# A change to a kernel

A Trainium2 kernel in raw Bass. Each change is traced through the code before it is run; then its result is given, and at the end why.

## The inputs

From the reference program:

~~~python
kernel_name = 'mk_gnn_preln_d1_gnn_r8_954763'
_drawn_inputs = setup_inputs
def setup_inputs(seed: int=0):
    np.random.seed(seed)
    _w = jnp.asarray
    def _rec_inputs():
        import jax
        import jax.numpy as jnp
        _gk = jax.random.key(seed)
        x = -0.000202 + 1 * jax.random.normal(jax.random.fold_in(_gk, 1), (12500, 128), jnp.float32)
        src = jax.random.randint(jax.random.fold_in(_gk, 2), (400000,), 0, 12500, jnp.int32)
        dst = jax.random.randint(jax.random.fold_in(_gk, 3), (400000,), 0, 12500, jnp.int32)
        _o = jnp.argsort(dst, stable=True)
        src = src[_o]
        dst = dst[_o]
        return (x, src, dst)
    x, src, dst = _rec_inputs()
    def _L0_gnn_setup():
        import jax, jax.numpy as jnp
        import numpy as np
        N_NODES = 6250
        N_EDGES = 100000
        DIM = 128
        BN_EPS = 1e-05
        key = jax.random.key(seed)
        ks = jax.random.split(key, 12)
        d = DIM
        s = 1.0 / np.sqrt(d)
        x = jax.random.normal(ks[0], (N_NODES, d), dtype=jnp.float32)
        edge_index = jax.random.randint(ks[1], (2, N_EDGES), 0, N_NODES, dtype=jnp.int64)
        W_msg = jax.random.uniform(ks[2], (d, d), jnp.float32, -s, s)
        b_msg = jax.random.uniform(ks[3], (d,), jnp.float32, -s, s)
        sa = 1.0 / np.sqrt(2 * d)
        W_att = jax.random.uniform(ks[4], (2 * d, 1), jnp.float32, -sa, sa)
        b_att = jax.random.uniform(ks[5], (1,), jnp.float32, -sa, sa)
        W_ih = jax.random.uniform(ks[6], (3 * d, d), jnp.float32, -s, s)
        b_ih = jax.random.uniform(ks[7], (3 * d,), jnp.float32, -s, s)
        W_hh = jax.random.uniform(ks[8], (3 * d, d), jnp.float32, -s, s)
        b_hh = jax.random.uniform(ks[9], (3 * d,), jnp.float32, -s, s)
        gamma = jnp.ones((d,), jnp.float32)
        beta = jnp.zeros((d,), jnp.float32)
        return {'x': x, 'edge_index': edge_index, 'W_msg': W_msg, 'b_msg': b_msg, 'W_att': W_att, 'b_att': b_att, 'W_ih': W_ih, 'b_ih': b_ih, 'W_hh': W_hh, 'b_hh': b_hh, 'gamma': gamma, 'beta': beta}
    _L0_gnn_all = _L0_gnn_setup()
    _L0_gnn_in = {k: v for k, v in _L0_gnn_all.items() if k in ('W_msg', 'b_msg', 'W_att', 'b_att', 'W_ih', 'b_ih', 'W_hh', 'b_hh', 'gamma', 'beta')}
    del _L0_gnn_all
    return {'x': x, 'src': src, 'dst': dst, 'L0_gnn_W_msg': _L0_gnn_in['W_msg'], 'L0_gnn_b_msg': _L0_gnn_in['b_msg'], 'L0_gnn_W_att': _L0_gnn_in['W_att'], 'L0_gnn_b_att': _L0_gnn_in['b_att'], 'L0_gnn_W_ih': _L0_gnn_in['W_ih'], 'L0_gnn_b_ih': _L0_gnn_in['b_ih'], 'L0_gnn_W_hh': _L0_gnn_in['W_hh'], 'L0_gnn_b_hh': _L0_gnn_in['b_hh'], 'L0_gnn_gamma': _L0_gnn_in['gamma'], 'L0_gnn_beta': _L0_gnn_in['beta']}
def setup_inputs(seed=0):
    import zlib
    import numpy as np
    out = dict(_drawn_inputs(seed))
    spreads = {'L0_gnn_gamma': (1.0, 0.2), 'L0_gnn_beta': (0.0, 0.1)}
    factors = {'L0_gnn_b_ih': 4.688, 'L0_gnn_b_hh': 4.889}
    for name, (base, spread) in spreads.items():
        noise = np.random.default_rng([zlib.crc32(name.encode()), seed]).standard_normal(out[name].shape)
        drawn = base * np.exp(spread * noise) if base else spread * noise
        out[name] = jnp.asarray(drawn.astype(out[name].dtype))
    for name, factor in factors.items():
        out[name] = (out[name] * factor).astype(out[name].dtype)
    return out
~~~

## The kernel

This version passes the check below. Parts that the changes do not touch are left out, as marked.

~~~python
from contextlib import ExitStack
import concourse.bass as bass
from concourse import mybir
F32 = mybir.dt.float32
BF16 = mybir.dt.bfloat16
I32 = mybir.dt.int32
U32 = mybir.dt.uint32
ALU = mybir.AluOpType
ACT = mybir.ActivationFunctionType
AX_X = mybir.AxisListType.X
ENGINE = mybir.EngineType
P = 128
CHUNK = 512
TPC = CHUNK // P
EPS = 1e-5
BLOCKS = 51
UNITS = BLOCKS + 1
STEPS_U = 40
SET = 40
GROUP = 10
GROUPS_S = SET // GROUP
SPARSE = 1520
SETS = SPARSE // SET
GROUPS = SPARSE // GROUP
LAST_TILES = 10
WIN = 64
PAIR = 2
PAIRS_B = P // PAIR
BATCH = 8
BEATS = PAIRS_B // BATCH
PER_BEAT = STEPS_U // BEATS
PARTS = 36
PARTS_AT = 3
DENSE_AT = 7
SET_LAG = 2
GRU_AT = (2, 10, 18, 26, 33)
RZ_AT = (8, 16, 23, 32, 39)
U_AT = (10, 18, 25, 34, 40)
N_AT = (13, 21, 28, 37, 43)
NEW_AT = (15, 23, 30, 39, 45)
NEW_BACK_AT = 22
ROWS_RING = 10
GATES_RING = 8
GATES_EARLY = 8
ZEROED = 384
STEP = 128
BOUNDED = "node ids: 0 to the number of nodes by their definition, then held at the first dense node"
def first_tile(u):
    return (SPARSE - LAST_TILES) * u // BLOCKS if u <= BLOCKS else SPARSE
def tiles_before(u, s):
    n = first_tile(u + 1) - first_tile(u)
    return first_tile(u) + (min(s, n) if u == BLOCKS else s * n // STEPS_U)
def tile_at(u, s):
    t = tiles_before(u, s)
    return t if tiles_before(u, s + 1) > t else None
def groups_before(u, s):
    if u == BLOCKS and s > LAST_TILES + SET_LAG:
        return GROUPS
    return GROUPS_S * (max(0, tiles_before(u, s) - SET_LAG) // SET)
def scattered_at(t):
    k, i = t // SET, t % SET
    if k == 0 or i > 3:
        return (t,)
    return ((), (), (t - 2, t - 1), (t - 1, t))[i]
def groups_needed(j):
    return min(GROUPS, 16 * (j // 5) + (6, 9, 12, 15, 18)[j % 5])
def gru_jobs(steps):
    jobs, at, gathered = [], {}, 0
    for u in range(UNITS):
        for slot, s in enumerate(GRU_AT):
            if slot in ((4,) if u == BLOCKS else (1, 3)):
                continue
            ready = sum(1 for j in range(gathered, steps) if groups_needed(j) <= groups_before(u, s))
            if slot == 0 and u >= 2:
                job = ("dense", u - 2)
            elif slot and ready >= (2 if slot == 2 and u < BLOCKS else 1):
                job = ("gather", gathered)
                gathered += 1
            else:
                continue
            at[u, slot] = len(jobs)
            jobs.append(job)
    jobs.append(("dense", BLOCKS - 1))
    jobs += [("gather", j) for j in range(gathered, steps)]
    return jobs, at
def dense_at(u, s):
    return (u + 1, s - DENSE_AT) if s >= DENSE_AT else (u, s + STEPS_U - DENSE_AT)
def slices_of(part, total):
    return range(part * total // PARTS, (part + 1) * total // PARTS)
def up(n, m):
    return -(-n // m) * m
def tiles_of(width):
    return [(j, min(P, width - j * P)) for j in range(-(-width // P))]
def wait_reuse(engine, semaphore, times):
    if not (isinstance(times, int) and times <= 0):
        engine.wait_ge(semaphore, times)
def gnn_program(nc, x, src, dst, W_msg, b_msg, W_att, b_att, W_ih, b_ih, W_hh, b_hh, gamma, beta, out):
    NODES, D = x.shape
    EDGES = src.shape[0]
    assert D == P and EDGES % P == 0
    TILES = EDGES // P
    ROW = D + 1
    WIDE = D + 2
    HI = -(-NODES // P)
    CHUNKS = -(-NODES // CHUNK)
    LAST = NODES - (CHUNKS - 1) * CHUNK
    D0 = NODES - BLOCKS * P
    GEDGES = GROUP * P
    GROWS = GROUPS // 2
    STEPS = -(-D0 // STEP)
    LAST_STEP = D0 - (STEPS - 1) * STEP
    KEYS = 2 * HI
    QCOLS = -(-BLOCKS * PAIRS_B // P)
    QHALF = -(-QCOLS // 2)
    HALVES = (range(0, QHALF), range(QHALF, QCOLS))
    TURNS = -(-QHALF // 4)
    TURNED = 12 + 2 * TURNS
    ALL_TURNED = TURNED + 2 * TURNS
    QTILES = QCOLS * P
    COARSE = next(r for r in range(P, 0, -1) if TILES % r == 0)
    FINE = TILES // COARSE
    JOBS, JOB_AT = gru_jobs(STEPS)
    B_FIRST = up(D0 + P, CHUNK) // P
# ... lines 124 to 128 left out
    table = nc.dram_tensor("node_table", (NODES, ROW), F32, kind="Internal").ap()
    hT_dram = nc.dram_tensor("hT_spill", (P, NODES), F32, kind="Internal").ap()
    b_dram = nc.dram_tensor("dst_scores", (HI * P,), F32, kind="Internal").ap()
    idx_dram = nc.dram_tensor("sparse_src", (P, SPARSE), U32, kind="Internal").ap()
    rel_dram = nc.dram_tensor("sparse_dst", (P, SPARSE), F32, kind="Internal").ap()
    lo_dram = nc.dram_tensor("dense_lo", (P, QTILES), BF16, kind="Internal").ap()
    key_dram = nc.dram_tensor("dense_key", (P, 2 * QTILES), BF16, kind="Internal").ap()
    hn_dram = nc.dram_tensor("dense_new", (P, BLOCKS * P), F32, kind="Internal").ap()
    slow_agg = nc.dram_tensor("slow_agg", (NODES, D), F32, kind="Internal").ap()
    b_row = b_dram.rearrange("(o n) -> o n", o=1)
    b_col = b_dram.rearrange("(n o) -> n o", o=1)
    def width_of(c):
        return LAST if c == CHUNKS - 1 else CHUNK
    with ExitStack() as ctx:
        def sb(name, shape, dt=F32):
            return ctx.enter_context(nc.sbuf_tensor(name, shape, dt))
        def sem(name):
            return ctx.enter_context(nc.semaphore(name))
        def sems(name, n):
            return [sem(f"{name}{i}") for i in range(n)]
        AGG_W = up(D0 + WIN, 4)
        A_W = HI * P
        A1_AT, A0_AT = AGG_W, AGG_W + A_W
        M_AT = A0_AT + A_W
        big = sb("big", [P, M_AT + HI * WIDE])
        def part(at, width, rows=P):
            return big[0:rows, at:at + width]
        agg = part(0, AGG_W)
        LN_AT, KEY_AT = (A0_AT, A1_AT) if BLOCKS % 2 else (A1_AT, A0_AT)
# ... lines 158 to 160 left out
        def place(width, rows=P):
            spot[0] += width
            return part(spot[0] - width, width, rows)
# ... lines 164 to 203 left out
        X_AT = up(NODES, P)
        x_again = part(X_AT, HI * P).rearrange("p (t d) -> p t d", d=P)
        X_EARLY = (A0_AT - X_AT) // CHUNK
        X_DMAS = CHUNKS - 1 + len(tiles_of(LAST))
# ... lines 208 to 223 left out
        s_h = place(P)
        ones_end = place(P)
        ident_end = place(P)
        small = sb("small", [P, 12])
        eps, b_rz, gamma_c, beta_c = small[:, 0:1], small[:, 1:3], small[:, 3:4], small[:, 4:5]
        bad_row, bn_mv, bn = small[:, 5:6], small[:, 6:8], small[:, 8:12]
        ones = sb("ones", [P, P])[:, :]
        ident = sb("ident", [P, P])[:, :]
        lane = sb("lane", [P, WIN])
        lane_lo = sb("lane_lo", [P, P, 2], BF16)
        lane_key = sb("lane_key", [P, KEYS], BF16)
        gates = sb("gates", [P, 6, P])
        b_gates = sb("b_gates", [P, 6])
        group_at = sb("group_at", [1, GROUPS], I32)
        bad = sb("bad", [P, 6])
        bad_all = sb("bad_all", [1, 1], I32)
        set_idx = sb("set_idx", [P, 2, SET], U32)
        set_rel = sb("set_rel", [P, 2, SET])
        set_lo = sb("set_lo", [P, 2, PAIRS_B], BF16)
        set_key = sb("set_key", [P, 2, 2 * PAIRS_B], BF16)
        set_score = sb("set_score", [P, 2, P])
        set_win = sb("set_win", [P, 2, GROUPS_S, WIN])
        row_ring = sb("row_ring", [P, ROWS_RING, ROW])
        gate_ring = sb("gate_ring", [P, GATES_RING, WIN])
        lo_hot = sb("lo_hot", [P, 2, BATCH // 2, P, 2], BF16)
        key_hot = sb("key_hot", [P, 2, BATCH, HI, 2], BF16)
        h_blk = sb("h_blk", [P, 2, P])
        n_blk = sb("n_blk", [P, P])
        z_blk = sb("z_blk", [P, P])
        agg_blk = sb("agg_blk", [P, P])
        bn_all = sb("bn_all", [P, BLOCKS + STEPS, 6])
        ps = ctx.enter_context(nc.psum_tensor("ps", [P, 8, 512], F32))
        AM_BANK, SP_BANK, LANE_BANK, GRU_BANK = 4, 5, 6, 7
        def ps_rows(b, j):
            return ps[:, 2 + 2 * b + j // 2, (j % 2) * 256:(j % 2) * 256 + WIDE]
        def ps_pairs(q, j):
            return ps[:, 2 * (q % 2) + j // 2, (j % 2) * 256:(j % 2) * 256 + KEYS].rearrange("p (h w) -> p h w", w=2)
        def ps_quad(q):
            return ps[:, 2 * (q % 2):2 * (q % 2) + 2, :].rearrange("p b (t k) -> p (b t) k", t=2)[:, :, 0:KEYS].rearrange(
                "p t (h w) -> p h t w", w=2)
        def ps_window(g):
            return ps[:, SP_BANK, (g % GROUPS_S) * WIN:(g % GROUPS_S + 1) * WIN]
        ps_lane_lo = ps[:, LANE_BANK, 0:P]
        ps_lane_key = ps[:, LANE_BANK, P:P + HI]
        def turn_bank(e):
            return 6 + e % 2 if e < 11 else e % 2 if e < TURNED else (AM_BANK, GRU_BANK)[e % 2]
        def gru_sums(w):
            return [ps[:, GRU_BANK, g * P:g * P + w] for g in range(4)]
        table_consts = sem("table_consts")
        gru_consts = sem("gru_consts")
        ones_made = sem("ones_made")
        consts_made = sem("consts_made")
# ... lines 276 to 310 left out
        bad_summed = sem("bad_summed")
        bad_known = sem("bad_known")
        bases_made = sem("bases_made")
        b_rz_made = sem("b_rz_made")
        agg_zeroed = sem("agg_zeroed")
        set_loaded = sems("set_loaded", 2)
        keys_loaded = sems("keys_loaded", 2)
        score_loaded = sems("score_loaded", 2)
        lanes_kept = sem("lanes_kept")
        gathered = sems("gathered", ROWS_RING)
        gates_ready = sem("gates_ready")
        masks_ready = sem("masks_ready")
        tiles_summed = sem("tiles_summed")
        groups_added = sem("groups_added")
        hots_ready = sem("hots_ready")
        pairs_built = sem("pairs_built")
        pairs_kept = sem("pairs_kept")
        gates_dense = sem("gates_dense")
        block_parts = sem("block_parts")
# ... lines 330 to 372 left out
        def if_slow(eng, engine):
            eng.wait_ge(bad_known, 1)
            _, (total,) = nc.values_load_multi_w_load_instructions(
                bad_all[0:1, 0:1], engines=[engine], min_val=0, max_val=EDGES,
                skip_runtime_bounds_check_because="a count of windows: 0 to their number")
            register = eng.alloc_register(f"slow_{engine.name}")
            eng.reg_mov(register, total)
            return eng.If_ne(register, 0)
        def group_bases(first, n, engine):
            _, values = nc.values_load_multi_w_load_instructions(
                group_at[0:1, bass.ds(first, n)], engines=[engine], min_val=0, max_val=D0,
                skip_runtime_bounds_check_because=BOUNDED)
            return list(values)
        def set_ready(engine, k):
            engine.wait_ge(set_loaded[k % 2], 16 * (2 + GROUPS_S) * (k // 2 + 1))
        def keys_ready(engine, b):
            engine.wait_ge(keys_loaded[b % 2], 32 * (b // 2 + 1))
        def nodes_of(k):
            kind, i = JOBS[k]
            return (D0 + i * P, P) if kind == "dense" else (i * STEP, min(STEP, D0 - i * STEP))
        def entry_of(k):
            kind, i = JOBS[k]
            return i if kind == "dense" else BLOCKS + i
        def new_at(k):
            kind, i = JOBS[k]
            at, w = nodes_of(k)
            return h_blk[:, k % 2, :] if kind == "dense" and i < BLOCKS - 2 else part(at, w)
        def job_at(u, s, steps):
            for slot, step in enumerate(steps):
                v = u - (step // STEPS_U)
                if s == step % STEPS_U and (v, slot) in JOB_AT:
                    return JOB_AT[v, slot]
            return None
        def all_slow_tiles(eng, slow_tile):
            slow_tile(0, 0)
            slow_tile(0, 1)
            with eng.Fori(1, TILES // 2) as q:
                slow_tile(q, 0)
                slow_tile(q, 1)
            slow_tile(TILES // 2, 0)
        block = ctx.enter_context(nc.Block())
        @block.sync
        def _(sp):
            def load_x(c):
                wait_reuse(sp, z_done, c - 3)
                if width_of(c) == CHUNK:
                    sp.dma_start(xbuf[:, c % 4, :, :], x[c * CHUNK:(c + 1) * CHUNK, :].rearrange("(t p) d -> p t d", p=P)
                                 ).then_inc(x_loaded[c % 4], 16)
                else:
                    for j, n in tiles_of(LAST):
                        sp.dma_start(xbuf[0:n, c % 4, j, :], x[c * CHUNK + j * P:c * CHUNK + j * P + n, :]
                                     ).then_inc(x_loaded[c % 4], 16)
            def store_h(c):
                sp.wait_ge(h_done, c + 1)
                sp.dma_start(hT_dram[:, c * CHUNK:c * CHUNK + width_of(c)], hbuf[:, c % 2, 0:width_of(c)]
                             ).then_inc(h_stored[c % 2], 16)
            def store_rows(c):
                sp.wait_ge(rows_done, c + 1)
                if width_of(c) == CHUNK:
                    sp.dma_start(table[c * CHUNK:(c + 1) * CHUNK, :].rearrange("(t p) d -> p t d", p=P),
                                 m_all[:, c * TPC:(c + 1) * TPC, 0:ROW]).then_inc(table_stored, 16)
                else:
                    for j, n in tiles_of(LAST):
                        sp.dma_start(table[c * CHUNK + j * P:c * CHUNK + j * P + n, :],
                                     m_all[0:n, c * TPC + j, 0:ROW]).then_inc(table_stored, 16)
            def store_scores(half):
                rows = (slice(0, B_FIRST), slice(B_FIRST, HI))[half]
                sp.wait_ge(edges_kept, 11 + half)
                sp.dma_start(b_dram.rearrange("(h p) -> h p", p=P)[rows, :], b_turned[half]
                             ).then_inc(scores_stored[half], 16)
            def store_dense(half):
                q = HALVES[half]
                sp.wait_ge(edges_kept, (TURNED, ALL_TURNED)[half])
                sp.dma_start(lo_dram[:, q[0] * P:(q[-1] + 1) * P], lo_out[half].bitcast(BF16)[:, 0:len(q) * P]
                             ).then_inc(dense_stored[half], 16)
                sp.dma_start(key_dram[:, 2 * q[0] * P:2 * (q[-1] + 1) * P], key_out[half].bitcast(BF16)[:, 0:2 * len(q) * P]
                             ).then_inc(dense_stored[half], 16)
            def load_set(k):
                sp.dma_start(set_idx[:, k % 2, :], idx_dram[:, k * SET:(k + 1) * SET]).then_inc(set_loaded[k % 2], 16)
                sp.dma_start(set_rel[:, k % 2, :], rel_dram[:, k * SET:(k + 1) * SET]).then_inc(set_loaded[k % 2], 16)
                for g, base in enumerate(group_bases(k * GROUPS_S, GROUPS_S, ENGINE.SP)):
                    sp.dma_start(set_win[:, k % 2, g, :], b_row[:, bass.ds(base, WIN)].broadcast_to((P, WIN))
                                 ).then_inc(set_loaded[k % 2], 16)
            def load_keys(b):
                sp.dma_start(set_lo[:, b % 2, :], lo_dram[:, b * PAIRS_B:(b + 1) * PAIRS_B]).then_inc(keys_loaded[b % 2], 16)
                sp.dma_start(set_key[:, b % 2, :], key_dram[:, 2 * b * PAIRS_B:2 * (b + 1) * PAIRS_B]
                             ).then_inc(keys_loaded[b % 2], 16)
            def load_score(b):
                sp.dma_start(set_score[:, b % 2, :], b_row[:, D0 + b * P:D0 + (b + 1) * P].broadcast_to((P, P))
                             ).then_inc(score_loaded[b % 2], 16)
            def load_h(k):
                at, w = nodes_of(k)
                sp.dma_start(h_blk[:, k % 2, 0:w], hT_dram[:, at:at + w]).then_inc(h_loaded[k % 2], 16)
            def after_new(k):
                kind, b = JOBS[k]
                sp.wait_ge(new_done, k + 1)
                if kind == "dense" and b < BLOCKS - 2:
                    sp.dma_start(hn_dram[:, b * P:(b + 1) * P], h_blk[:, k % 2, :]).then_inc(new_stored, 16)
                    sp.wait_ge(new_stored, 16 * (b + 1))
                if k + 2 < len(JOBS):
                    load_h(k + 2)
# ... lines 474 to 516 left out
            def x_rows(c):
                return x[c * CHUNK:(c + 1) * CHUNK, :].rearrange("(p t) d -> p t d", t=TPC)
            def load_x_again(c):
                if width_of(c) == CHUNK:
                    sp.dma_start(x_again[:, c * TPC:(c + 1) * TPC, :], x_rows(c)).then_inc(x_back, 16)
                else:
                    for j, n in tiles_of(LAST):
                        sp.dma_start(x_again[0:n, c * TPC + j, :], x[c * CHUNK + j * P:c * CHUNK + j * P + n, :]
                                     ).then_inc(x_back, 16)
            def free_part(b, end):
                h = -(-(end - (LN_AT, KEY_AT)[b % 2]) // P)
                return next(i for i in range(PARTS) if slices_of(i, HI).stop >= h)
            def x_parts(b, s):
                chunks = range(X_EARLY) if b == BLOCKS - 2 else range(X_EARLY, CHUNKS)
                return [c for c in chunks if free_part(b, X_AT + (c + 1) * CHUNK) + PARTS_AT == s]
            for u in range(UNITS):
# ... lines 533 to 538 left out
                for s in range(STEPS_U):
                    t = tile_at(u, s)
                    if t is not None and t % SET == 0 and t and t // SET + 1 < SETS:
                        sp.wait_ge(tiles_summed, t)
                        load_set(t // SET + 1)
                    k = job_at(u, s, NEW_AT)
                    if k is not None:
                        after_new(k)
                    if u == BLOCKS - 1 and s == NEW_BACK_AT:
                        sp.wait_ge(block_parts, PARTS * (BLOCKS - 2) + free_part(BLOCKS - 2, D0 + (BLOCKS - 2) * P) + 1)
                        sp.dma_start(part(D0 + P, (BLOCKS - 3) * P), hn_dram[:, P:(BLOCKS - 2) * P]).then_inc(new_back, 16)
                    for c in x_parts(u - 1, s) if u >= BLOCKS - 1 else ():
                        sp.wait_ge(block_parts, PARTS * (u - 1) + s - PARTS_AT + 1)
                        load_x_again(c)
                    if u == BLOCKS and s == LAST_TILES + SET_LAG + 1:
                        sp.wait_ge(groups_added, GROUPS)
                        sp.dma_start(part(D0, P), hn_dram[:, 0:P]).then_inc(new_back, 16)
            with if_slow(sp, ENGINE.SP):
                sp.wait_ge(new_back, 32)
                sp.wait_ge(new_done, len(JOBS))
                sp.wait_ge(slow_zeroed, 1)
                for t in range(HI):
                    n = min(P, NODES - t * P)
                    sp.dma_start(slow_agg[t * P:t * P + n, :], s_zero[0:n, :]).then_inc(slow_cleared, 16)
                sp.wait_ge(slow_cleared, 16 * HI)
                def slow_tile(q, par):
                    t = 2 * q + par
                    wait_reuse(sp, slow_scattered[1 - par], (q + par) * 16)
                    sp.sem_inc(waits_passed, 1)
                    sp.dma_start(s_edge_i[:, 0:1], src[bass.ds(t * P, P)].rearrange("(e o) -> e o", o=1)
                                 ).then_inc(slow_src[par], 16)
                    sp.dma_start(s_edge_i[:, 1:2], dst[bass.ds(t * P, P)].rearrange("(e o) -> e o", o=1)
                                 ).then_inc(slow_dst[par], 16)
                    sp.dma_start(s_dstrow_i, dst[bass.ds(t * P, P)].rearrange("(o e) -> o e", o=1).broadcast_to((P, P))
                                 ).then_inc(slow_dsts[par], 16)
# ... lines 574 to 576 left out
                def slow_step(k, at, w, dense):
                    wait_reuse(sp, slow_new, k)
                    sp.sem_inc(waits_passed, 1)
                    if dense is not None:
                        wait_reuse(sp, slow_stored, dense * 16)
                        sp.sem_inc(waits_passed, 1)
                    sp.dma_start(s_nodes[0:w, :], slow_agg[bass.ds(at, w), :]).then_inc(slow_nodes, 16)
                    sp.dma_start(s_h[:, 0:w], hT_dram[:, bass.ds(at, w)]).then_inc(slow_nodes, 16)
                    if dense is not None:
                        sp.wait_ge(slow_new, k + 1)
                        sp.sem_inc(waits_passed, 1)
                        sp.dma_start(hn_dram[:, bass.ds(dense * P, P)], s_h).then_inc(slow_stored, 16)
# ... lines 589 to 607 left out
            sp.wait_ge(o_stored, 16 * (CHUNKS - 1 + len(tiles_of(LAST))))
        @block.gpsimd
        def _(pool):
            nc.gpsimd.memset(ones, 1.0).then_inc(ones_made, 1)
            nc.gpsimd.memset(eps[:, :], EPS).then_inc(consts_made, 1)
            nc.gpsimd.memset(b_table[:, D:ROW], 0.0).then_inc(consts_made, 1)
            nc.gpsimd.memset(bad[:, :], 0.0).then_inc(consts_made, 1)
            nc.gpsimd.iota(q_at, [[PAIR * P, QCOLS]], base=D0, channel_multiplier=PAIR,
                           allow_small_or_imprecise_dtypes=True).then_inc(consts_made, 1)
            nc.gpsimd.iota(lane[:, :], [[1, WIN]], base=0, channel_multiplier=0,
                           allow_small_or_imprecise_dtypes=True).then_inc(consts_made, 1)
            nc.gpsimd.iota(lane_lo[:, :, :], [[1, P], [0, 2]], base=0, channel_multiplier=0,
                           allow_small_or_imprecise_dtypes=True).then_inc(consts_made, 1)
            nc.gpsimd.iota(lane_key[:, :], [[1, KEYS]], base=0, channel_multiplier=0,
                           allow_small_or_imprecise_dtypes=True).then_inc(consts_made, 1)
            nc.gpsimd.memset(m_all[:, HI - 1, :], 0.0).then_inc(consts_made, 1)
            nc.gpsimd.memset(agg[:, 0:ZEROED], 0.0).then_inc(consts_made, 1)
            pool.wait_ge(ones_made, 1)
            nc.gpsimd.affine_select(out=ident, in_=ones, compare_op=ALU.is_equal, fill=0.0, base=0,
                                    pattern=[[1, P]], channel_multiplier=-1).then_inc(consts_made, 1)
            nc.gpsimd.memset(row_next, float(NODES)).then_inc(q_line_made, 1)
            nc.gpsimd.iota(starts[:, FINE:FINE + 1], [[0, 1]], base=0, channel_multiplier=FINE,
                           allow_small_or_imprecise_dtypes=True).then_inc(q_line_made, 1)
            nc.gpsimd.iota(q_line, [[PAIR, QCOLS * P]], base=D0, channel_multiplier=0,
                           allow_small_or_imprecise_dtypes=True).then_inc(q_line_made, 1)
            def found(c):
                return bass.IndirectOffsetOnAxis(ap=q_idx.bitcast(U32)[:, c:c + 1], axis=0)
            def half_of(buffers, half, width):
                n = len(HALVES[half])
                return buffers[half].bitcast(I32)[:, 0:n * width].rearrange("p (c e) -> p c e", e=width)
            by_tile = dst.rearrange("(t e) -> t e", e=P)
            for half in range(2):
                rows = half_of(wins, half, P)
                pool.wait_ge(tiles_found, half + 1)
                for i, c in enumerate(HALVES[half]):
                    nc.gpsimd.indirect_dma_start(rows[:, i, :], None, by_tile, found(c)).then_inc(tile_gathered[half], 16)
            for half in range(2):
                pool.wait_ge(tile_gathered[half], 16 * len(HALVES[half]))
# ... lines 646 to 651 left out
            for t in range(SPARSE):
                if t % SET == 0:
                    set_ready(pool, t // SET)
                wait_reuse(pool, tiles_summed, t + 1 - ROWS_RING)
                nc.gpsimd.indirect_dma_start(
                    row_ring[:, t % ROWS_RING, :], None, table,
                    bass.IndirectOffsetOnAxis(ap=set_idx[:, t // SET % 2, t % SET:t % SET + 1], axis=0)
                ).then_inc(gathered[t % ROWS_RING], 16)
            pool.wait_ge(block_parts, PARTS * BLOCKS)
            nc.gpsimd.memset(ones_end, 1.0).then_inc(ident_made, 1)
            pool.wait_ge(ident_made, 1)
            nc.gpsimd.affine_select(out=ident_end, in_=ones_end, compare_op=ALU.is_equal, fill=0.0, base=0,
                                    pattern=[[1, P]], channel_multiplier=-1).then_inc(ident_made, 1)
            with if_slow(pool, ENGINE.Pool):
                pool.wait_ge(slow_cleared, 16 * HI)
                def slow_tile(q, par):
                    def edge(i):
                        return bass.IndirectOffsetOnAxis(ap=s_idx[:, i:i + 1], axis=0)
                    pool.wait_ge(slow_idx, 2 * q + (par + 1))
                    pool.sem_inc(waits_passed, 1)
                    nc.gpsimd.indirect_dma_start(s_row, None, table, edge(0)).then_inc(slow_rows[par], 16)
                    nc.gpsimd.indirect_dma_start(s_score, None, b_col, edge(1)).then_inc(slow_scores[par], 16)
                    nc.gpsimd.indirect_dma_start(s_agg, None, slow_agg, edge(1)).then_inc(slow_aggs[par], 16)
                    pool.wait_ge(slow_made, 2 * q + (par + 1))
                    pool.sem_inc(waits_passed, 1)
                    nc.gpsimd.indirect_dma_start(slow_agg, edge(1), s_new, None).then_inc(slow_scattered[par], 16)
                all_slow_tiles(pool, slow_tile)
        @block.scalar
        def _(act):
# ... lines 681 to 704 left out
            def cast_lo(half):
                act.wait_ge(lo_made, half + 1)
                cols = slice(0, len(HALVES[half]) * P)
                nc.scalar.copy(near[half][:, cols], near[half].bitcast(I32)[:, cols]).then_inc(lo_cast, 1)
# ... lines 709 to 760 left out
            def gate(t):
                wait_reuse(act, tiles_summed, t + 1 - GATES_RING)
                if t % SET == 0:
                    set_ready(act, t // SET)
                act.wait_ge(gathered[t % ROWS_RING], 16 * (t // ROWS_RING + 1))
                nc.scalar.activation(gate_ring[:, t % GATES_RING, :], set_win[:, t // SET % 2, t % SET // GROUP, :], ACT.Sigmoid,
                                     bias=row_ring[:, t % ROWS_RING, D:ROW]).then_inc(gates_ready, 1)
            def dense_gate(b, h):
                return nc.scalar.activation(a_buf[b % 2][:, h, :], set_score[:, b % 2, :], ACT.Sigmoid, bias=m_all[:, h, D:ROW])
            def gru_rz(k, w):
                act.wait_ge(gru_summed, k + 1)
                wait_reuse(act, new_done, k)
                nc.scalar.activation(n_blk[:, 0:w], gru_sums(w)[0], ACT.Sigmoid, bias=b_rz[:, 0:1])
                nc.scalar.activation(z_blk[:, 0:w], gru_sums(w)[1], ACT.Sigmoid, bias=b_rz[:, 1:2]).then_inc(rz_done, 1)
            def gru_n(k, w):
                act.wait_ge(u_done, k + 1)
                nc.scalar.activation(n_blk[:, 0:w], n_blk[:, 0:w], ACT.Tanh, bias=b_gates[:, 2:3]).then_inc(n_done, 1)
# ... lines 778 to 820 left out
                def slow_tile(q, par):
                    act.wait_ge(slow_rows[par], q * 16 + 16)
                    act.wait_ge(slow_scores[par], q * 16 + 16)
                    nc.scalar.activation(s_att, s_row[:, D:ROW], ACT.Sigmoid, bias=s_score).then_inc(slow_att, 1)
                all_slow_tiles(act, slow_tile)
                def slow_step(k, w):
                    act.wait_ge(slow_sums, k + 1)
                    nc.scalar.activation(n_blk[:, 0:w], gru_sums(w)[0], ACT.Sigmoid, bias=b_rz[:, 0:1])
                    nc.scalar.activation(z_blk[:, 0:w], gru_sums(w)[1], ACT.Sigmoid, bias=b_rz[:, 1:2]
                                         ).then_inc(slow_rz, 1)
                    act.wait_ge(slow_u, k + 1)
                    nc.scalar.activation(n_blk[:, 0:w], n_blk[:, 0:w], ACT.Tanh, bias=b_gates[:, 2:3]).then_inc(slow_n, 1)
# ... lines 833 to 848 left out
        def _(dve):
            made = [0]
            def link(ins):
                made[0] += 1
                ins.then_inc(line, 1)
                dve.wait_ge(line, made[0])
            def at(row, width):
                return row.unsqueeze(2).broadcast_to((P, row.shape[1], width))
            def cols_of(half):
                return slice(HALVES[half][0], HALVES[half][-1] + 1)
            def grid(buffer, half, width):
                n = len(HALVES[half])
                return buffer[:, 0:n * width].rearrange("p (c e) -> p c e", e=width)
            def find_starts():
                dve.wait_ge(starts_loaded, 64)
                dve.wait_ge(q_line_made, 3)
                nc.vector.tensor_copy(starts[:, 0:FINE], dst_tiles.rearrange("r (f e) -> r f e", e=P)[:, :, 0])
                link(nc.vector.tensor_copy(row_first, dst_tiles[:, 0:1]))
                nc.vector.memset(row_first[0:1, :], -1.0)
                link(nc.vector.tensor_copy(row_next[0:COARSE - 1, :], next_i[0:COARSE - 1, :]))
            def count_below(half, rows, width):
                cols, below = cols_of(half), grid(cmps, half, width)
                link(nc.vector.tensor_tensor(below, grid(rows.bitcast(I32), half, width), at(q_at[:, cols], width), ALU.is_lt))
                link(nc.vector.tensor_reduce(q_cnt[:, cols], below, AX_X, ALU.add))
                return cols
# ... lines 874 to 887 left out
            def find_firsts(half):
                dve.wait_ge(tile_gathered[half], 16 * len(HALVES[half]))
                cols = count_below(half, wins[half], P)
                link(nc.vector.scalar_tensor_tensor(out=q_first[:, cols], in0=q_tile[:, cols], scalar=float(P),
                                                    in1=q_cnt[:, cols], op0=ALU.mult, op1=ALU.add))
                nc.vector.tensor_scalar(q_idx.bitcast(U32)[:, cols], q_first[:, cols], float(EDGES - P), None, ALU.min
                                        ).then_inc(firsts_found, 1)
            def make_keys(half):
# ... lines 896 to 911 left out
                nc.vector.scalar_tensor_tensor(out=window, in0=window, scalar=200.0, in1=cmps[:, 0:n],
                                               op0=ALU.mult, op1=ALU.add).then_inc(key_made, 1)
                dve.wait_ge(key_made, half + 1)
            def sparse_windows():
# ... lines 916 to 993 left out
            dve.wait_ge(gru_consts, 16 * 10)
            nc.vector.tensor_tensor(b_rz[:, :], b_gates[:, 0:2], b_gates[:, 3:5], ALU.add).then_inc(b_rz_made, 1)
            make_keys(0)
            make_keys(1)
            dve.wait_ge(line, made[0])
            nc.vector.tensor_reduce(bad_row[:, :], bad[:, :], AX_X, ALU.add).then_inc(bad_counted, 1)
            def lo_hots(b, batch):
                first = batch * BATCH
                nc.vector.tensor_tensor(
                    lo_hot[:, batch % 2, :, :, :], ps_lane_lo.bitcast(BF16).rearrange("p (l w) -> p l w", w=2).unsqueeze(1).broadcast_to(
                        (P, BATCH // 2, P, 2)),
                    set_lo[:, b % 2, first:first + BATCH].rearrange("p (j w) -> p j w", w=2).unsqueeze(2).broadcast_to(
                        (P, BATCH // 2, P, 2)), ALU.is_equal)
            def key_hots(b, batch):
                first = 2 * batch * BATCH
                nc.vector.tensor_tensor(
                    key_hot[:, batch % 2, :, :, :],
                    ps_lane_key.bitcast(BF16).rearrange("p (h w) -> p h w", w=2).unsqueeze(1).broadcast_to(
                        (P, BATCH, HI, 2)),
                    set_key[:, b % 2, first:first + 2 * BATCH].rearrange("p (j w) -> p j w", w=2).unsqueeze(2).broadcast_to(
                        (P, BATCH, HI, 2)), ALU.is_equal).then_inc(hots_ready, 1)
            def next_batch(u, beat):
                b, batch = (u, beat + 1) if beat + 1 < BEATS else (u + 1, 0)
                return (b, batch) if b < BLOCKS else None
            def mask(t):
                dve.wait_ge(gates_ready, t + 1)
                hot = gate_ring[:, t % GATES_RING, :]
                nc.vector.scalar_tensor_tensor(out=hot, in0=lane[:, :], scalar=set_rel[:, t // SET % 2, t % SET:t % SET + 1],
                                               in1=hot, op0=ALU.is_equal, op1=ALU.mult).then_inc(masks_ready, 1)
            def add_group(g, base):
                if g % GROUPS_S == 0:
                    dve.wait_ge(tiles_summed, (g // GROUPS_S + 1) * SET)
                wait_reuse(dve, groups_added, g)
                window = agg[:, bass.ds(base, WIN)]
                nc.vector.tensor_tensor(window, ps_window(g), window, ALU.add).then_inc(groups_added, 1)
            def set_bases(k):
                return group_bases(k * GROUPS_S, GROUPS_S, ENGINE.DVE)
            def add_set(k, bases):
                for i, base in enumerate(bases):
                    add_group(k * GROUPS_S + i, base)
            def keep_pairs(b, q):
                if q == 0:
                    dve.wait_ge(gates_dense, b + 1)
                dve.wait_ge(pairs_built, b * (2 * BEATS) + (q + 1))
                a = a_buf[b % 2][:, :, q * BATCH:(q + 1) * BATCH].rearrange("p h (t w) -> p h t w", w=2)
                nc.vector.tensor_tensor(a, ps_quad(q), a, ALU.mult).then_inc(pairs_kept, 1)
            def keep_block(b):
                dve.wait_ge(block_parts, b * PARTS + PARTS)
                if ("dense", b - 1) in JOBS:
                    dve.wait_ge(gru_summed, JOBS.index(("dense", b - 1)) + 1)
                nc.vector.tensor_copy(agg_blk[:, :], ps[:, AM_BANK, 0:P]).then_inc(block_kept, 1)
            def gru_u(k, w):
                dve.wait_ge(rz_done, k + 1)
                t = n_blk[:, 0:w]
                nc.vector.scalar_tensor_tensor(out=t, in0=gru_sums(w)[3], scalar=b_gates[:, 5:6], in1=t,
                                               op0=ALU.add, op1=ALU.mult).then_inc(gru_line, 1)
                dve.wait_ge(gru_line, k * 4 + 1)
                nc.vector.tensor_tensor(t, gru_sums(w)[2], t, ALU.add).then_inc(u_done, 1)
            def gru_new(k, w, new, entry):
                dve.wait_ge(n_done, k + 1)
                h = h_blk[:, k % 2, 0:w]
                nc.vector.tensor_tensor(h, h, n_blk[:, 0:w], ALU.subtract).then_inc(gru_line, 1)
                dve.wait_ge(gru_line, k * 4 + 2)
                nc.vector.tensor_tensor(h, z_blk[:, 0:w], h, ALU.mult).then_inc(gru_line, 1)
                dve.wait_ge(gru_line, k * 4 + 3)
                nc.vector.tensor_tensor(new, n_blk[:, 0:w], h, ALU.add).then_inc(gru_line, 1)
                dve.wait_ge(gru_line, k * 4 + 4)
                nc.vector.bn_stats(bn_all[:, entry, :], new).then_inc(new_done, 1)
            dve.wait_ge(edges_kept, 11)
            nc.vector.tensor_copy(ps_lane_lo, lane_lo[:, :, :].rearrange("p l w -> p (l w)").bitcast(F32))
            nc.vector.tensor_copy(ps_lane_key, lane_key[:, :].bitcast(F32)).then_inc(lanes_kept, 1)
            keys_ready(dve, 0)
            dve.wait_ge(lanes_kept, 1)
            lo_hots(0, 0)
            key_hots(0, 0)
            bases = ()
            for u in range(UNITS):
                builds = u < BLOCKS
                for s in range(STEPS_U):
                    beat, i = s // PER_BEAT, s % PER_BEAT
                    t = tile_at(u, s)
                    if t is not None:
                        if t % SET == 0:
                            set_ready(dve, t // SET)
                        if t % SET == SET_LAG - 1 and t > SET:
                            add_set(t // SET - 1, bases)
                        mask(t)
                    if u == BLOCKS and s == LAST_TILES + SET_LAG:
                        add_set(SETS - 1, bases)
                    if s == 1 and u > 1:
                        keep_block(u - 2)
                    if i == 1 and beat and builds:
                        keep_pairs(u, 2 * beat - 1)
                    if s == 1 and u:
                        keep_pairs(u - 1, 2 * BEATS - 1)
                    if builds and i in (2, 3) and next_batch(u, beat):
                        b, batch = next_batch(u, beat)
                        if i == 2:
# ... lines 1092 to 1125 left out
            with if_slow(dve, ENGINE.DVE):
                nc.vector.memset(s_zero, 0.0).then_inc(slow_zeroed, 1)
                def slow_tile(q, par):
# ... lines 1129 to 1140 left out
                    dve.wait_ge(slow_aggs[par], q * 16 + 16)
                    nc.vector.tensor_tensor(s_new, ps[:, SP_BANK, 0:P], s_agg, ALU.add).then_inc(slow_made, 1)
                all_slow_tiles(dve, slow_tile)
                def slow_step(k, w, new, entry):
                    dve.wait_ge(slow_turned, k + 1)
                    nc.vector.tensor_copy(agg_blk[:, 0:w], ps[:, SP_BANK, 0:w]).then_inc(slow_kept, 1)
                    dve.wait_ge(slow_rz, k + 1)
                    t = n_blk[:, 0:w]
                    nc.vector.scalar_tensor_tensor(out=t, in0=gru_sums(w)[3], scalar=b_gates[:, 5:6], in1=t,
                                                   op0=ALU.add, op1=ALU.mult).then_inc(slow_line, 1)
                    dve.wait_ge(slow_line, k * 4 + (TILES + 1))
                    nc.vector.tensor_tensor(t, gru_sums(w)[2], t, ALU.add).then_inc(slow_u, 1)
                    dve.wait_ge(slow_n, k + 1)
                    nc.vector.tensor_tensor(s_h[:, 0:w], s_h[:, 0:w], t, ALU.subtract).then_inc(slow_line, 1)
                    dve.wait_ge(slow_line, k * 4 + (TILES + 2))
                    nc.vector.tensor_tensor(s_h[:, 0:w], z_blk[:, 0:w], s_h[:, 0:w], ALU.mult).then_inc(slow_line, 1)
                    dve.wait_ge(slow_line, k * 4 + (TILES + 3))
                    nc.vector.tensor_tensor(new, t, s_h[:, 0:w], ALU.add).then_inc(slow_line, 1)
                    dve.wait_ge(slow_line, k * 4 + (TILES + 4))
                    nc.vector.bn_stats(bn_all[:, bass.ds(entry, 1), :].rearrange("p o s -> p (o s)"), new
# ... lines 1161 to 1191 left out
        def _(pe):
# ... lines 1193 to 1221 left out
            def read_starts(half):
                pe.wait_ge(tile_hots, half + 1)
                for i in range(len(HALVES[half])):
                    last = nc.tensor.matmul(ps[:, 6 + half, i * (FINE + 1):(i + 1) * (FINE + 1)],
                                            near[half][0:COARSE, i * P:(i + 1) * P], starts, start=True, stop=True)
                last.then_inc(starts_read, 1)
# ... lines 1228 to 1253 left out
                    turn_edges(10)
            for e in range(11, TURNED):
                turn_edges(e)
            pe.wait_ge(b_rz_made, 1)
            pe.wait_ge(edges_kept, TURNED)
            def scatter(t):
                g = t // GROUP
                pe.wait_ge(masks_ready, t + 1)
                if t % SET == 0:
                    wait_reuse(pe, groups_added, g)
                nc.tensor.matmul(ps_window(g), row_ring[:, t % ROWS_RING, 0:D],
                                 gate_ring[:, t % GATES_RING, :], start=t % GROUP == 0, stop=t % GROUP == GROUP - 1
                                 ).then_inc(tiles_summed, 1)
            def build(b, q):
                batch = q // 2
                pe.wait_ge(hots_ready, b * BEATS + batch + 1)
                wait_reuse(pe, pairs_kept, b * (2 * BEATS) + (q - 1))
                for j in range(4):
                    t = 4 * (q % 2) + j
                    last = nc.tensor.matmul(ps_pairs(q, j), lo_hot[:, batch % 2, t // 2, :, t % 2], key_hot[:, batch % 2, t, :, :],
                                            start=True, stop=True)
                last.then_inc(pairs_built, 1)
            def block_part(b, h):
                return nc.tensor.matmul(ps[:, AM_BANK, 0:P], m_all[:, h, 0:D], a_buf[b % 2][:, h, :],
                                        start=h == 0, stop=h == HI - 1)
            def gru_sum(total, w, a, h):
                *rz_sums, i_n, h_n = total
                for g, both in enumerate(rz_sums):
                    nc.tensor.matmul(both, gates[:, 3 + g, :], h, start=True, stop=False)
                    nc.tensor.matmul(both, gates[:, g, :], a, start=False, stop=True)
                nc.tensor.matmul(h_n, gates[:, 5, :], h, start=True, stop=True)
                return nc.tensor.matmul(i_n, gates[:, 2, :], a, start=True, stop=True)
            def gru(k):
                kind, i = JOBS[k]
                at, w = nodes_of(k)
                pe.wait_ge(h_loaded[k % 2], 16 * (k // 2 + 1))
                wait_reuse(pe, u_done, k)
                if kind == "dense":
                    pe.wait_ge(block_kept, i + 1)
                    a = agg_blk[:, :]
                else:
                    pe.wait_ge(groups_added, groups_needed(i))
                    a = agg[:, at:at + w]
                gru_sum(gru_sums(w), w, a, h_blk[:, k % 2, 0:w]).then_inc(gru_summed, 1)
# ... lines 1298 to 1324 left out
            with if_slow(pe, ENGINE.PE):
                def slow_tile(q, par):
                    pe.wait_ge(slow_msg, 2 * q + (par + 1))
                    nc.tensor.matmul(ps[:, SP_BANK, 0:P], s_same, s_msg, start=True, stop=True).then_inc(slow_summed, 1)
                all_slow_tiles(pe, slow_tile)
                def slow_step(k, w):
                    pe.wait_ge(slow_nodes, 32 * k + 32)
                    nc.tensor.transpose(ps[:, SP_BANK, 0:w], s_nodes[0:w, :], ident_end[0:w, 0:w]).then_inc(slow_turned, 1)
                    pe.wait_ge(slow_kept, k + 1)
                    gru_sum(gru_sums(w), w, agg_blk[:, 0:w], s_h[:, 0:w]).then_inc(slow_sums, 1)
# ... lines 1335 to 1350 left out
_INS = ['x', 'src', 'dst', 'L0_gnn_W_msg', 'L0_gnn_b_msg', 'L0_gnn_W_att', 'L0_gnn_b_att', 'L0_gnn_W_ih',
        'L0_gnn_b_ih', 'L0_gnn_W_hh', 'L0_gnn_b_hh', 'L0_gnn_gamma', 'L0_gnn_beta']
def kernel(**inputs):
# ... lines 1354 to 1359 left out
    for name in _INS:
        a = _np.ascontiguousarray(inputs[name])
        arrays[f"in_{name}_dram"] = a
        args.append(nc.dram_tensor(f"in_{name}_dram", a.shape, _mybir.dt.from_np(a.dtype), kind="ExternalInput").ap())
    shape = inputs['x'].shape
    args.append(nc.dram_tensor("out_0_dram", shape, _mybir.dt.float32, kind="ExternalOutput").ap())
# ... lines 1366 to 1369 left out
~~~

## The check

Each version is built for the chip and then run in the instruction-level simulator with its race detector on. The run must end, and the outputs must be finite and agree with the reference within bounds. A version can fail by a data race, a semaphore race, a deadlock, NaN or inf, wrong values, a read of memory that it has not written, or a refusal by the build. The simulator fills memory that was never written with NaN and refuses most reads of bytes that still belong to an earlier tile.

## Change 1, to the kernel above

~~~diff
--- before.py
+++ after.py
@@ -33,6 +33,7 @@
 PARTS_AT = 3
 DENSE_AT = 7
 SET_LAG = 2
+ADDED_LAG = SET_LAG + GROUPS_S
 GRU_AT = (2, 10, 18, 26, 33)
 RZ_AT = (8, 16, 23, 32, 39)
 U_AT = (10, 18, 25, 34, 40)
@@ -54,14 +55,14 @@
     t = tiles_before(u, s)
     return t if tiles_before(u, s + 1) > t else None
 def groups_before(u, s):
-    if u == BLOCKS and s > LAST_TILES + SET_LAG:
+    if u == BLOCKS and s > LAST_TILES + ADDED_LAG:
         return GROUPS
-    return GROUPS_S * (max(0, tiles_before(u, s) - SET_LAG) // SET)
+    return GROUPS_S * (max(0, tiles_before(u, s) - ADDED_LAG) // SET)
 def scattered_at(t):
     k, i = t // SET, t % SET
-    if k == 0 or i > 3:
+    if k == 0 or i > 1:
         return (t,)
-    return ((), (), (t - 2, t - 1), (t - 1, t))[i]
+    return ((), (t - 1, t))[i]
 def groups_needed(j):
     return min(GROUPS, 16 * (j // 5) + (6, 9, 12, 15, 18)[j % 5])
 def gru_jobs(steps):
@@ -230,8 +231,10 @@
         ones = sb("ones", [P, P])[:, :]
         ident = sb("ident", [P, P])[:, :]
         lane = sb("lane", [P, WIN])
-        lane_lo = sb("lane_lo", [P, P, 2], BF16)
-        lane_key = sb("lane_key", [P, KEYS], BF16)
+        lanes = sb("lanes", [P, GROUPS_S * WIN])
+        lane_lo = lanes[:, 0:P].bitcast(BF16).rearrange("p (l w) -> p l w", w=2)
+        lane_key = lanes[:, P:P + HI].bitcast(BF16)
+        set_sums = lanes[:, :].rearrange("p (g n) -> p g n", n=WIN)
         gates = sb("gates", [P, 6, P])
         b_gates = sb("b_gates", [P, 6])
         group_at = sb("group_at", [1, GROUPS], I32)
@@ -263,6 +266,7 @@
                 "p t (h w) -> p h t w", w=2)
         def ps_window(g):
             return ps[:, SP_BANK, (g % GROUPS_S) * WIN:(g % GROUPS_S + 1) * WIN]
+        ps_lanes = ps[:, LANE_BANK, 0:P + HI]
         ps_lane_lo = ps[:, LANE_BANK, 0:P]
         ps_lane_key = ps[:, LANE_BANK, P:P + HI]
         def turn_bank(e):
@@ -317,6 +321,7 @@
         keys_loaded = sems("keys_loaded", 2)
         score_loaded = sems("score_loaded", 2)
         lanes_kept = sem("lanes_kept")
+        sums_kept = sem("sums_kept")
         gathered = sems("gathered", ROWS_RING)
         gates_ready = sem("gates_ready")
         masks_ready = sem("masks_ready")
@@ -550,7 +555,7 @@
                     for c in x_parts(u - 1, s) if u >= BLOCKS - 1 else ():
                         sp.wait_ge(block_parts, PARTS * (u - 1) + s - PARTS_AT + 1)
                         load_x_again(c)
-                    if u == BLOCKS and s == LAST_TILES + SET_LAG + 1:
+                    if u == BLOCKS and s == LAST_TILES + ADDED_LAG + 1:
                         sp.wait_ge(groups_added, GROUPS)
                         sp.dma_start(part(D0, P), hn_dram[:, 0:P]).then_inc(new_back, 16)
             with if_slow(sp, ENGINE.SP):
@@ -616,9 +621,9 @@
                            allow_small_or_imprecise_dtypes=True).then_inc(consts_made, 1)
             nc.gpsimd.iota(lane[:, :], [[1, WIN]], base=0, channel_multiplier=0,
                            allow_small_or_imprecise_dtypes=True).then_inc(consts_made, 1)
-            nc.gpsimd.iota(lane_lo[:, :, :], [[1, P], [0, 2]], base=0, channel_multiplier=0,
+            nc.gpsimd.iota(lane_lo, [[1, P], [0, 2]], base=0, channel_multiplier=0,
                            allow_small_or_imprecise_dtypes=True).then_inc(consts_made, 1)
-            nc.gpsimd.iota(lane_key[:, :], [[1, KEYS]], base=0, channel_multiplier=0,
+            nc.gpsimd.iota(lane_key, [[1, KEYS]], base=0, channel_multiplier=0,
                            allow_small_or_imprecise_dtypes=True).then_inc(consts_made, 1)
             nc.gpsimd.memset(m_all[:, HI - 1, :], 0.0).then_inc(consts_made, 1)
             nc.gpsimd.memset(agg[:, 0:ZEROED], 0.0).then_inc(consts_made, 1)
@@ -1021,16 +1026,16 @@
                 nc.vector.scalar_tensor_tensor(out=hot, in0=lane[:, :], scalar=set_rel[:, t // SET % 2, t % SET:t % SET + 1],
                                                in1=hot, op0=ALU.is_equal, op1=ALU.mult).then_inc(masks_ready, 1)
             def add_group(g, base):
-                if g % GROUPS_S == 0:
-                    dve.wait_ge(tiles_summed, (g // GROUPS_S + 1) * SET)
+                dve.wait_ge(sums_kept, g // GROUPS_S + 1)
                 wait_reuse(dve, groups_added, g)
                 window = agg[:, bass.ds(base, WIN)]
-                nc.vector.tensor_tensor(window, ps_window(g), window, ALU.add).then_inc(groups_added, 1)
+                nc.vector.tensor_tensor(window, set_sums[:, g % GROUPS_S, :], window, ALU.add).then_inc(groups_added, 1)
             def set_bases(k):
                 return group_bases(k * GROUPS_S, GROUPS_S, ENGINE.DVE)
-            def add_set(k, bases):
-                for i, base in enumerate(bases):
-                    add_group(k * GROUPS_S + i, base)
+            def keep_set(k):
+                dve.wait_ge(tiles_summed, (k + 1) * SET)
+                wait_reuse(dve, groups_added, k * GROUPS_S)
+                nc.vector.tensor_copy(lanes[:, :], ps[:, SP_BANK, 0:GROUPS_S * WIN]).then_inc(sums_kept, 1)
             def keep_pairs(b, q):
                 if q == 0:
                     dve.wait_ge(gates_dense, b + 1)
@@ -1060,8 +1065,7 @@
                 dve.wait_ge(gru_line, k * 4 + 4)
                 nc.vector.bn_stats(bn_all[:, entry, :], new).then_inc(new_done, 1)
             dve.wait_ge(edges_kept, 11)
-            nc.vector.tensor_copy(ps_lane_lo, lane_lo[:, :, :].rearrange("p l w -> p (l w)").bitcast(F32))
-            nc.vector.tensor_copy(ps_lane_key, lane_key[:, :].bitcast(F32)).then_inc(lanes_kept, 1)
+            nc.vector.tensor_copy(ps_lanes, lanes[:, 0:P + HI]).then_inc(lanes_kept, 1)
             keys_ready(dve, 0)
             dve.wait_ge(lanes_kept, 1)
             lo_hots(0, 0)
@@ -1076,10 +1080,15 @@
                         if t % SET == 0:
                             set_ready(dve, t // SET)
                         if t % SET == SET_LAG - 1 and t > SET:
-                            add_set(t // SET - 1, bases)
+                            keep_set(t // SET - 1)
                         mask(t)
+                        if t > SET and SET_LAG <= t % SET < ADDED_LAG:
+                            of = t % SET - SET_LAG
+                            add_group((t // SET - 1) * GROUPS_S + of, bases[of])
                     if u == BLOCKS and s == LAST_TILES + SET_LAG:
-                        add_set(SETS - 1, bases)
+                        keep_set(SETS - 1)
+                        for of, base in enumerate(bases):
+                            add_group((SETS - 1) * GROUPS_S + of, base)
                     if s == 1 and u > 1:
                         keep_block(u - 2)
                     if i == 1 and beat and builds:
@@ -1260,7 +1269,7 @@
                 g = t // GROUP
                 pe.wait_ge(masks_ready, t + 1)
                 if t % SET == 0:
-                    wait_reuse(pe, groups_added, g)
+                    wait_reuse(pe, sums_kept, t // SET)
                 nc.tensor.matmul(ps_window(g), row_ring[:, t % ROWS_RING, 0:D],
                                  gate_ring[:, t % GATES_RING, :], start=t % GROUP == 0, stop=t % GROUP == GROUP - 1
                                  ).then_inc(tiles_summed, 1)
~~~

### Trace

1. The diff, hunk by hunk.
   - Constants: `ADDED_LAG = 2 + 4 = 6`.
   - `groups_before` uses `ADDED_LAG`, so the list `JOBS` may change.
   - `scattered_at`: the PE holds back only tile 40k and issues 40k and 40k+1 together.
   - SBUF: `lane_lo` and `lane_key` become views of the new `lanes` [128, 256] F32. `set_sums` views all of it.
   - PSUM: `ps_lanes` names columns 0:226 of bank 6.
   - New semaphore `sums_kept`.
   - SP: the load of `part(D0, P)` moves from s = 13 to s = 17 in unit 51.
   - GpSimd: two iotas write the views.
   - DVE: `add_group` reads `set_sums` and waits `sums_kept`. `keep_set` copies bank 5 into `lanes`. `add_set` goes away.
   - DVE: one copy fills `ps_lanes`, not two.
   - DVE loop: `keep_set` at i = 1, one `add_group` at each of i = 2..5, and the last set at s = 12 of unit 51.
   - PE: `scatter` waits `sums_kept` at least `t // SET`.

2. Shapes of the views. HI = ceil(12500/128) = 98 and KEYS = 196. `lane_lo` is 128 F32 columns seen as 256 BF16, split into (128, 2). `lane_key` is columns 128:226 seen as 196 BF16. `set_sums` is 4 x 64 = 256 columns. 226 fits in 256, and the two iotas touch disjoint bytes. The iota patterns [[1, 128], [0, 2]] and [[1, 196]] match. Bitcast followed by rearrange on a slice is already the form of `ps_lane_lo.bitcast(BF16).rearrange(...)`.

3. Is anything unwritten read? The copy to `ps_lanes` reads `lanes[:, 0:P + HI]`, exactly the columns the iotas write. Columns 226:256 are first written by `keep_set(0)`, which writes all 256, before any `set_sums` read. Its source, `ps[:, SP_BANK, 0:256]`, is covered by the windows of groups 0..3, each started by `start=t % GROUP == 0`. The single copy keeps the raw bits as the two did, with 4-byte elements into PSUM.

4. Space. `big` is 6036 + 2 x 12544 + 98 x 130 = 43864 columns, 175456 bytes. The other tiles: small 48, ones and ident 1024, lane 256, lanes 1024, gates 3072, b_gates 24, group_at 608, bad and bad_all 28, set_idx and set_rel 640, set_lo 256, set_key 512, set_score 1024, set_win 2048, row_ring 5160, gate_ring 2048, lo_hot 4096, key_hot 6272, h_blk 1024, three blocks 1536, bn_all 2352. These add to 33052. The total is 208508 of the about 208 KiB that the Trainium skill's SBUF page gives as usable on this chip. The growth is 1024 - 512 - 392 = 120 bytes, so the sum leaves about 4,300 bytes less small paddings.

5. Does `keep_set(0)` overwrite `lanes` while it is still needed as lane numbers? The visible reader is the copy on DVE, followed by `dve.wait_ge(lanes_kept, 1)`. `lo_hots` and `key_hots` read the PSUM copies. `mask` reads `lane`, a separate tile. Whether find_tiles, make_keys or slow_tile read the old names is left out. The first two run before the loop; slow_tile runs after it and only on a nonzero count.

6. First boundary, k = 1. At t = 40 the DVE does `set_ready` and `mask(40)`; the PE scatters nothing. At t = 41 the DVE runs `keep_set(0)`: `tiles_summed` at least 40, and `wait_reuse(..., 0)` is skipped. Tiles 0..39 were all issued by the PE at steps up to t = 39, since k == 0 gives `(t,)`. Then comes `mask(41)`. The PE at t = 41 runs `scatter(40)`, waiting masks 41 and `sums_kept` 1, then `scatter(41)`, waiting masks 42. The DVE needs neither of those scatters to reach them, so no cycle forms. Ring check: gate 48 waits `tiles_summed` 41, which `scatter(40)` gives earlier than before.

7. The PSUM bank. Can the PE write bank 5 while `keep_set(k)` reads it? The copy begins after 40(k+1) matmuls completed, and matmul 40(k+1) waits `sums_kept` k+1, incremented by the copy itself on completion. PE order covers the later ones of the set. Both directions are held, and the bank is released after one copy rather than four adds.

8. Adds. At t = 42, 43, 44, 45: `of` = 0, 1, 2, 3, groups 0..3. Each waits `sums_kept` 1 (the read after the copy on the same engine) and `groups_added` g (overlapping windows of `agg`). Next boundary, t = 81: `keep_set(1)` waits `groups_added` 4, so no add still reads `lanes`. Middle, k = 19: `keep_set(18)` at t = 761 waits 760 tiles and 72 groups; adds 72..75 follow at 762..765. `t > SET` excludes t = 2..5, where no set is complete. Both tensor inputs of the add start at partition 0 in SBUF, so they share a quadrant, and the output aliases `window` exactly, as before.

9. Last set. Unit 51 holds tiles 1510..1519 at s = 0..9. Groups 144..147 are added at t = 1482..1485 in unit 50. At s = 12, `keep_set(37)` waits `tiles_summed` 1520 and `groups_added` 148; groups 148..151 follow, to 152. The PE issued tile 1519 at its own step without needing anything of s = 12.

10. Are `bases` still those of the old set at i = 2..5? The assignment from `set_bases` is in the left-out part of the DVE loop. Formerly the values had to live until i = 1; now they must live until i = 5. A reload in i = 1..4 would give later groups the wrong windows. Nothing printed puts it there, so this stays an open dependency, not a finding.

11. `groups_before`. The value 4k needs tiles_before at least 40k + 6, meaning tile 40k+5 and its add lie in an earlier step. That is exact. For unit 51: s = 2 has 1512 tiles, (1506)//40 = 37, 148 groups; s = 10 gives the same; s = 18 exceeds 16 and gives 152, with the adds at s = 12. So no GRU step at the PE waits on an add that the DVE issues later.

12. Does a changed `JOBS` break something? Needs near the end: j = 43 needs 143, j = 44 needs 146, j = 45 needs 150, j = 46 needs 152. 144 groups now need 1446 tiles, which unit 48 reaches at s = 35, after slot 4 (s = 33), where 1442 was met at s = 29. So job 43 moves into unit 49. Job 44 needs 1486 tiles, reached in unit 50 at s = 8, before slot 2. Jobs 45 and 46 take slots 2 and 3 of unit 51. Every consumer goes by index in `JOBS` or by `job_at`: h_loaded, u_done, `JOBS.index(("dense", b - 1))`. Dense jobs keep slot 0. The shift is consistent on all engines, as far as printed.

13. SP at s = 17. `after_new` at s = 15 now precedes the wait for 152 groups. It waits on `new_done` from the DVE at s = 15, which follows the DVE adds at s = 12 and needs no `new_back` in the printed `gru_new`. The target `part(D0, P)` overlaps the last windows, and `groups_added` 152 still guards it. A later arrival of `new_back` only delays its waiters. `load_set` depends on `tiles_summed` only and is unaffected.

14. Other waits lost with `add_set`: its `tiles_summed` wait moved to `keep_set`, which every add follows through `sums_kept`. The wait that guards zeroed `agg` beyond column 384 is not printed; the first add merely moves later. One more semaphore is taken; the total cannot be counted from the printed lines.

15. Weighing. No fault is established. The riskiest new access is the overwrite of `lanes` by `keep_set`, closed by `wait_reuse(dve, groups_added, k * GROUPS_S)` and, for the first set, by the wait on `lanes_kept`. The remaining doubt is the unseen reload point of `bases`, which would show as wrong values. The forecast is that the version passes.

Verdict before the run: it passes the check (chance of passing: 85 in 100).

### Result

The version passed the check. It also gave the right result on a Trainium2 chip.

## Why change 1 passed

A near version failed with a data race:

~~~text
PsumBankConflict: PSUM bank conflict (core 0): DVE READ(ps) and the earlier PE WRITE(ps) both use PSUM bank 2, partitions 0-31, and nothing orders them: the earlier instruction is PE instruction #497 and engine DVE is only synchronized with PE instructions through #483.
Prior Instruction I-31411 :  PE Matmult out=[dt.float32@ps_set+1280:[[4096, 128], [1, 196]]] in=[dt.bfloat16@key_hot_set+2548:[[3136, 128], [1, 196]], dt.bfloat16@lo_hot_set+1537:[[2048, 128], [2, 128]]] start_tensor_calc=True stop_tensor_calc=True tile_size=(128, 128) tile_position=(0, 0) 
[cut]
~~~

From that version to this one:

~~~diff
--- before.py
+++ after.py
@@ -1084,10 +1084,10 @@
                         mask(t)
                         if t > SET and SET_LAG <= t % SET < ADDED_LAG:
-                            i = t % SET - SET_LAG
-                            add_group((t // SET - 1) * GROUPS_S + i, bases[i])
+                            of = t % SET - SET_LAG
+                            add_group((t // SET - 1) * GROUPS_S + of, bases[of])
                     if u == BLOCKS and s == LAST_TILES + SET_LAG:
                         keep_set(SETS - 1)
-                        for i, base in enumerate(bases):
-                            add_group((SETS - 1) * GROUPS_S + i, base)
+                        for of, base in enumerate(bases):
+                            add_group((SETS - 1) * GROUPS_S + of, base)
                     if s == 1 and u > 1:
                         keep_block(u - 2)
~~~

The place most easily broken is the step index of the DVE loop. `beat, i = s // PER_BEAT, s % PER_BEAT` sets `i` before the new adds, and `if i == 1 and beat and builds:` reads it after them. The passing code names the add's offset `of`, so `i` survives.

In the near version `i = t % SET - SET_LAG` overwrote it. Traced by hand: in unit 1 tile 43 falls at s = 19, beat 3, where `i` should be 4 but became 1. `keep_pairs(1, 5)`, already issued at s = 16, was then issued again. Its wait for 22 `pairs_built` had long been met. By then `pairs_kept` could reach 22, so `build(1, 7)` could write the same banks.

The printed PE instruction fits: +1280 is bank 2, j = 1; key_hot +2548 and lo_hot +1537 are t = 5 of an odd batch, as in `build(1, 7)`. The DVE read is not named, so this pair is likely. The rule that nothing may leave a DVE read and a PE write of one bank and 32-partition quadrant unordered is in the message.

The new buffer itself holds: `keep_set` waits `tiles_summed` and `groups_added`, the adds and the next set's first matmul wait `sums_kept`.

The trace in hindsight. The forecast was right. Steps 6 to 9 decided it: they close the bank 5 and `lanes` handovers. The recount agrees on 208508 bytes, on 1446 tiles at s = 35 of unit 48, and on 148 groups at s = 10 of unit 51.

One real risk was never examined: whether the added DVE lines disturb a variable read further down the same step. Step 8 uses `of` without asking about `i`.

Step 10 left the reload of `bases` open, and step 5 the left-out readers of the lane names. The pass indicates both are sound for this input; the slow path is not shown to have run. Steps 12 and 14 also rested partly on left-out lines.

To carry over. When statements are added inside an unrolled Python loop that emits instructions, check every name they assign against the conditions tested later in the same iteration, since an overwritten step index repeats or skips instructions and their semaphore increments.
